# A change to a kernel

A Trainium2 kernel in Tile for eight cores. Each change is traced through the code before it is run; then its result is given, and at the end why.

## The inputs

From the reference program:

~~~python
kernel_name = 'mk_recurrent_d1_jaxref_r8_34bced'
_drawn_inputs = setup_float32
def setup_float32(seed: int=0):
    np.random.seed(seed)
    _w = jnp.asarray
    def _L0_attn_setup():
        import jax, jax.numpy as jnp
        import numpy as np
        HIDDEN = 256
        KEY = 256
        EPS = 1e-05
        key = jax.random.key(0)
        k1, k2, k3 = jax.random.split(key, 3)
        B, S = (4, 256)
        x = jax.random.normal(k1, (B, S, HIDDEN), dtype=jnp.float32)
        bq = 1.0 / np.sqrt(HIDDEN)
        qkv = jax.random.uniform(k2, (HIDDEN, KEY * 3), minval=-bq, maxval=bq, dtype=jnp.float32)
        bo = 1.0 / np.sqrt(KEY)
        o_proj = jax.random.uniform(k3, (KEY, HIDDEN), minval=-bo, maxval=bo, dtype=jnp.float32)
        gamma = jnp.ones((HIDDEN,), dtype=jnp.float32)
        beta = jnp.zeros((HIDDEN,), dtype=jnp.float32)
        return {'x': x, 'qkv': qkv, 'o_proj': o_proj, 'gamma': gamma, 'beta': beta}
    _L0_attn_in = _L0_attn_setup()
    def _L0_ffn_setup():
        import jax, jax.numpy as jnp
        import numpy as np
        B, S, H = (2, 64, 256)
        E, I, K = (64, 176, 6)
        NS = 2
        SH_I = I * NS
        key = jax.random.key(0)
        ks = jax.random.split(key, 6)
        s = 0.02
        return {'hidden_states': jax.random.normal(ks[0], (B, S, H), jnp.float32), 'gate_w': jax.random.normal(ks[1], (E, H), jnp.float32) * s, 'experts_w1': jax.random.normal(ks[2], (E, I, H), jnp.float32) * s, 'experts_w2': jax.random.normal(ks[3], (E, H, I), jnp.float32) * s, 'shared_gate_up': jax.random.normal(ks[4], (2 * SH_I, H), jnp.float32) * s, 'shared_down': jax.random.normal(ks[5], (H, SH_I), jnp.float32) * s}
    _L0_ffn_in = _L0_ffn_setup()
    _d = {'L0_attn_x': _L0_attn_in['x'], 'L0_attn_qkv': _L0_attn_in['qkv'], 'L0_attn_o_proj': _L0_attn_in['o_proj'], 'L0_attn_gamma': _L0_attn_in['gamma'], 'L0_attn_beta': _L0_attn_in['beta'], 'L0_ffn_gate_w': _L0_ffn_in['gate_w'], 'L0_ffn_experts_w1': _L0_ffn_in['experts_w1'], 'L0_ffn_experts_w2': _L0_ffn_in['experts_w2'], 'L0_ffn_shared_gate_up': _L0_ffn_in['shared_gate_up'], 'L0_ffn_shared_down': _L0_ffn_in['shared_down']}
    _x0 = _d['L0_attn_x']
    _d['L0_attn_x'] = jax.random.normal(jax.random.fold_in(jax.random.key(0), 1), (8, 256, 256), dtype=_x0.dtype)
    del _x0
    return _d
def setup_float32(seed=0):
    import zlib
    import numpy as np
    out = dict(_drawn_inputs(seed))
    spreads = {'L0_attn_gamma': (1.0, 0.6), 'L0_attn_beta': (0.0, 0.8)}
    factors = {'L0_attn_qkv': 8.0,
     'L0_attn_o_proj': 8.0,
     'L0_ffn_gate_w': 6.305,
     'L0_ffn_experts_w1': 5.911,
     'L0_ffn_experts_w2': 5.885,
     'L0_ffn_shared_gate_up': 5.643,
     'L0_ffn_shared_down': 5.642}
    for name, (base, spread) in spreads.items():
        noise = np.random.default_rng([zlib.crc32(name.encode()), seed]).standard_normal(out[name].shape)
        drawn = base * np.exp(spread * noise) if base else spread * noise
        out[name] = jnp.asarray(drawn.astype(out[name].dtype))
    for name, factor in factors.items():
        out[name] = (out[name] * factor).astype(out[name].dtype)
    return out
def setup_inputs():
    return {k: jnp.asarray(v).astype(jnp.bfloat16) for k, v in setup_float32(0).items()}
~~~

## The kernel

This version passes the check below.

~~~python
import concourse.bass as bass
import concourse.tile as tile
from concourse import mybir
from concourse.libnrt import PhysicalAddress, get_dma_mask_from_physical, logical_to_physical_core_id
from concourse.masks import make_identity
ET = mybir.EngineType
ALU = mybir.AluOpType
AF = mybir.ActivationFunctionType
AX = mybir.AxisListType
def input_shard_spec():
    eight = ("core_a", "core_b", "hbm")
    return {
        "L0_attn_x": (eight, None, None),
    }
def kernel(tc, ins, outs):
    nc = tc.nc
    f32 = mybir.dt.float32
    bf = mybir.dt.bfloat16
    x = ins["L0_attn_x"]
    w1 = ins["L0_ffn_experts_w1"]
    w2 = ins["L0_ffn_experts_w2"]
    sgu = ins["L0_ffn_shared_gate_up"]
    sdn = ins["L0_ffn_shared_down"]
    out = outs[0]
    G = [list(range(8))]
    EPS = 1e-5
    NT = 11
    from contextlib import ExitStack
    C = 48
    NG = C // 16
    with ExitStack() as es:
        sb = es.enter_context(tc.sbuf_pool(name="sb", bufs=1))
        wk = es.enter_context(tc.sbuf_pool(name="wk", bufs=3))
        ps_a = es.enter_context(tc.psum_pool(name="ps_a", bufs=1))
        ps_m = es.enter_context(tc.psum_pool(name="ps_m", bufs=6))
        def bank(shape, dt):
            return ps_m.tile(shape, dt, name="pm")
        xr = [sb.tile([128, 8, C, 2], bf, name=f"xr{j}") for j in range(8)]
        yr = [sb.tile([128, NG, 256], bf, name=f"yr{j}") for j in range(8)]
        oall = [[sb.tile([128, 4, 256], bf, name=f"oall{a}{g}") for g in range(2)] for a in range(2)]
        xo = sb.tile([128, 2, 256], bf, name="xo")
        w1s = sb.tile([128, NT, 256], bf, name="w1s")
        w2s = sb.tile([128, 8, 2, 176], bf, name="w2s")
        w2t = sb.tile([128, 4, 2, 2, 64], bf, name="w2t")
        nc.vector.memset(w2t[:, :, :, :, 48:64], 0.0)
        qkv = sb.tile([128, 2, 768], bf, name="qkv")
        wo = sb.tile([128, 2, 256], bf, name="wo")
        gts = sb.tile([64, 256], bf, name="gts")
        gam = sb.tile([128, 2], bf, name="gam")
        bet = sb.tile([128, 2], bf, name="bet")
        sgs = sb.tile([128, 6, 256], bf, name="sgs")
        sds = sb.tile([128, 2, 352], bf, name="sds")
        nc.sync.dma_start(out=xo[:], in_=x[0].rearrange("(a p) h -> p a h", p=128))
        nc.scalar.dma_start(out=gts[:], in_=ins["L0_ffn_gate_w"][:, :])
        pid = nc.sync.partition_id()
        w1f = w1[bass.ds(pid * 8, 8), :, :].flatten_outer_dims()
        nc.sync.dma_start(out=w1s[:], in_=w1f.rearrange("(m p) h -> p m h", p=128))
        nc.scalar.dma_start(out=gam[:], in_=ins["L0_attn_gamma"].rearrange("(a p) -> p a", p=128))
        nc.scalar.dma_start(out=bet[:], in_=ins["L0_attn_beta"].rearrange("(a p) -> p a", p=128))
        nc.sync.dma_start(out=qkv[:], in_=ins["L0_attn_qkv"][:, :].rearrange("(a p) n -> p a n", p=128))
        nc.sync.dma_start(out=w2s[:], in_=w2[bass.ds(pid * 8, 8), :, :].rearrange("e (p q) i -> p e q i", q=2))
        w2p = w2[bass.ds(pid * 8, 8), :, 128:176].rearrange("(t u) (p q) i -> u q p t i", u=2, q=2)
        for u in range(2):
            for q in range(2):
                nc.sync.dma_start(out=w2t[:, :, q, u, 0:48], in_=w2p[u, q])
        for g in range(2):
            nc.sync.dma_start(
                out=sgs[:, 3 * g : 3 * g + 2], in_=sgu[352 * g : 352 * g + 256, :].rearrange("(m p) h -> p m h", p=128)
            )
            nc.sync.dma_start(out=sgs[0:96, 3 * g + 2], in_=sgu[352 * g + 256 : 352 * g + 352, :])
        nc.sync.dma_start(out=sds[:], in_=sdn[:, :].rearrange("(a p) i -> p a i", p=128))
        nc.sync.dma_start(out=wo[:], in_=ins["L0_attn_o_proj"][:, :].rearrange("(a p) n -> p a n", p=128))
        nc.scalar.preload_act_table(AF.Silu)
        nones = sb.tile([128, 128], bf, name="nones")
        nc.vector.memset(nones[:], -1.0)
        acc = [ps_a.tile([128, 256], f32, name=f"acc{a}") for a in range(2)]
        def warm(n):
            for _ in range(n):
                nc.tensor.matmul(acc[0][:, 0:128], lhsT=nones[:], rhs=nones[:], start=True, stop=True)
        warm(17)
        idb = sb.tile([128, 128], bf, name="idb")
        make_identity(nc, idb[:])
        idf = sb.tile([128, 128], f32, name="idf")
        make_identity(nc, idf[:])
        ones = sb.tile([128, 128], bf, name="ones")
        nc.gpsimd.memset(ones[:], 1.0)
        tri = sb.tile([128, 128], bf, name="tri")
        nc.gpsimd.affine_select(
            out=tri[:], in_=ones[:], pattern=[[1, 128]], compare_op=ALU.is_gt, fill=0.0, base=0, channel_multiplier=-1
        )
        low = sb.tile([128, 128], bf, name="low")
        nc.gpsimd.affine_select(
            out=low[:], in_=ones[:], pattern=[[-1, 128]], compare_op=ALU.is_gt, fill=0.0, base=0, channel_multiplier=1
        )
        dup = sb.tile([128, 64], bf, name="dup")
        nc.gpsimd.tensor_tensor(out=dup[:], in0=idb[:, 0:64], in1=idb[:, 64:128], op=ALU.add)
        i32 = mybir.dt.int32
        kv32 = sb.tile([128, 256], i32, name="kv32")
        nc.gpsimd.iota(kv32[0:64], pattern=[[-1, 256]], base=256, channel_multiplier=0)
        nc.gpsimd.iota(kv32[64:128], pattern=[[-128, 2], [1, 128]], base=129, channel_multiplier=0)
        keyv = sb.tile([128, 256], bf, name="keyv")
        mask = sb.tile([128, 2, 2, 64], bf, name="mask")
        xTi = sb.tile([128, 768, 2], bf, name="xTi")
        nc.vector.memset(xTi[:, 0:256], 0.0)
        nc.vector.memset(xTi[:, 512:768], 0.0)
        xTb = xTi[:, 256:512].rearrange("p t h -> p h t")
        lrep = sb.tile([128, NG, 8, 16], bf, name="lrep")
        nc.vector.memset(lrep[:], 0.0)
        cv32 = sb.tile([128, NG], i32, name="cv32")
        nc.gpsimd.iota(cv32[:], pattern=[[64, NG]], base=8, channel_multiplier=1)
        chi = sb.tile([128, 3], f32, name="chi")
        for q in range(2):
            nc.gpsimd.memset(chi[64 * q : 64 * q + 64, 0:1], -8.0 * q)
            nc.gpsimd.memset(chi[64 * q : 64 * q + 64, 1:2], 1.0 - 2 * q)
            nc.gpsimd.memset(chi[64 * q : 64 * q + 64, 2:3], 2 * q - 1.0)
        cc = es.enter_context(
            tc.collective(
                replica_groups=G,
                shared_outs=[t[:] for t in xr] + [t[:] for t in yr] + [t[:] for ts in oall for t in ts],
                sems=14,
            )
        )
        sem = cc.sems
        es.enter_context(tc.manual_schedule(engines={ET.PE, ET.Activation, ET.DVE, ET.Pool}))
        w1T = sb.tile([128, 2, NT * 128 + 16], bf, name="w1T")
        nc.vector.memset(w1T[:, :, NT * 128 :], 0.0)
        w2T = sb.tile([128, 8, 256], bf, name="w2T")
        w2Tt = sb.tile([128, 4, 256], bf, name="w2Tt")
        sgT = sb.tile([128, 2, 704], bf, name="sgT")
        sdT = sb.tile([128, 3, 256], bf, name="sdT")
        def w1_pe(m0):
            k = min(4, NT - m0)
            p = bank([128, 2, 4, 128], bf)
            for hh in range(2):
                for m in range(k):
                    nc.tensor.transpose(p[:, hh, m], w1s[:, m0 + m, 128 * hh : 128 * hh + 128], idb[:])
            return m0, k, p
        def w1_ev(mkp, copy):
            m0, k, p = mkp
            copy(out=w1T[:, :, 128 * m0 : 128 * (m0 + k)].rearrange("p a (m i) -> p a m i", i=128), in_=p[:, :, 0:k])
        def w2_go(j, copy):
            p = bank([128, 4, 256], bf)
            for e in range(4):
                for q in range(2):
                    nc.tensor.transpose(p[:, e, 128 * q : 128 * q + 128], w2s[:, j + e, q, 0:128], idb[:])
            copy(out=w2T[:, j : j + 4], in_=p[:])
        def w2_tail(copy):
            p = bank([128, 4, 256], bf)
            for t in range(4):
                for q in range(2):
                    nc.tensor.transpose(p[:, t, 128 * q : 128 * q + 128], w2t[:, t, q].rearrange("p u i -> p (u i)"), idb[:])
            copy(out=w2Tt[:], in_=p[:])
        gT = sb.tile([128, 2, 64], bf, name="gT")
        gs = sb.tile([128, 64], f32, name="gs")
        cv = sb.tile([128, NG + 2], f32, name="cv")
        sel = sb.tile([128, 8, 16, 8], bf, name="sel")
        xn = sb.tile([128, 2, 256], f32, name="xn")
        xnb = sb.tile([128, 2, 256], bf, name="xnb")
        xn2 = sb.tile([128, 2, 256], f32, name="xn2")
        xoT = sb.tile([128, 2, 256], bf, name="xoT")
        mhalf = sb.tile([128, 2, 2], f32, name="mhalf")
        nc.vector.memset(mhalf[:], -0.5)
        mv = sb.tile([128, 2, 2], f32, name="mv")
        rr = sb.tile([128, 8, 2], f32, name="rr")
        m8 = sb.tile([128, 2, 8], f32, name="m8")
        nm = sb.tile([128, 2, 4], f32, name="nm")
        lg = sb.tile([128, 2, 64], f32, name="lg")
        th = sb.tile([128, 2, 64], f32, name="th")
        dn = sb.tile([128, 2, 64], f32, name="dn")
        em = sb.tile([128, 2, 64], f32, name="em")
        pc = sb.tile([128, 2, 128], bf, name="pc")
        posm = pc[:, :, 0:64]
        cb = pc[:, :, 64:128]
        pcT = sb.tile([128, 256], bf, name="pcT")
        key = sb.tile([128, 256], bf, name="key")
        lst = sb.tile([128, C // 2], bf, name="lst")
        idx = sb.tile([128, 8, 8, NG], mybir.dt.uint16, name="idx")
        px = bank([128, 2, 256], bf)
        for a in range(2):
            for hh in range(2):
                nc.tensor.transpose(px[:, hh, 128 * a : 128 * a + 128], xo[:, a, 128 * hh : 128 * hh + 128], idb[:])
        nc.scalar.copy(out=xoT[:], in_=px[:])
        warm(4)
        pg = bank([128, 2, 64], bf)
        for hh in range(2):
            nc.tensor.transpose(pg[:, hh], gts[:, 128 * hh : 128 * hh + 128], idb[0:64, 0:64])
        nc.scalar.copy(
            out=gT[:].rearrange("p h (j r) -> p h j r", r=8), in_=pg[:].rearrange("p h (r j) -> p h j r", j=8)
        )
        pgs = bank([128, 64], f32)
        for hh in range(2):
            nc.tensor.matmul(pgs[:], lhsT=ones[:], rhs=gT[:, hh], start=hh == 0, stop=hh == 1)
        nc.scalar.copy(out=gs[:], in_=pgs[:])
        for a in range(2):
            st = wk.tile([128, 6], f32, name="st")
            nc.vector.bn_stats(out=st[:], in_=xo[:, a])
            nc.vector.bn_aggr(out=mv[:, a], in_=st[:])
        nc.vector.tensor_scalar(out=rr[:, 6], in0=mv[:, :, 1], scalar1=EPS, scalar2=None, op0=ALU.add)
        nc.vector.tensor_scalar(out=rr[:, 7], in0=mv[:, :, 1], scalar1=1.0 + EPS, scalar2=EPS * EPS, op0=ALU.mult, op1=ALU.add)
        nc.vector.tensor_scalar(out=rr[:, 4], in0=mv[:, :, 0], scalar1=-1.0, scalar2=None, op0=ALU.mult)
        nc.gpsimd.tensor_tensor(out=rr[:, 0:2], in0=rr[:, 6:8], in1=mhalf[:], op=ALU.pow)
        nc.gpsimd.tensor_tensor(out=rr[:, 2], in0=rr[:, 4], in1=rr[:, 1], op=ALU.mult)
        nc.gpsimd.tensor_tensor(out=rr[:, 5], in0=rr[:, 4], in1=rr[:, 0], op=ALU.mult)
        nc.vector.tensor_copy(out=keyv[:], in_=kv32[:])
        g32 = sb.tile([128, 4], f32, name="g32")
        cmask = sb.tile([128, 256], f32, name="cmask")
        nc.gpsimd.tensor_copy(
            out=sel[:], in_=dup[:].rearrange("p (j r) -> p j r", r=8).unsqueeze(2).to_broadcast([128, 8, 16, 8])
        )
        pls = []
        for a in range(2):
            pl = bank([128, 64], f32)
            for hh in range(2):
                nc.tensor.matmul(pl[:], lhsT=xoT[:, hh, 128 * a : 128 * a + 128], rhs=gT[:, hh], start=hh == 0, stop=hh == 1)
            pls.append(pl)
        for a in range(2):
            nc.vector.scalar_tensor_tensor(
                out=lg[:, a], in0=gs[:], scalar=rr[:, 4, a : a + 1], in1=pls[a][:], op0=ALU.mult, op1=ALU.add
            )
        warm(10)
        for a in range(2):
            nc.vector.max(out=m8[:, a], in_=lg[:, a])
        maskf = mask[:].rearrange("p s q e -> p (s q) e")
        for a in range(2):
            nc.vector.tensor_scalar(
                out=maskf[:, 1:3] if a else maskf[:, 0:4:3], in0=lg[:, a].unsqueeze(1).to_broadcast([128, 2, 64]), scalar1=m8[:, a, 5:6], scalar2=None, op0=ALU.is_ge
            )
        nc.gpsimd.tensor_copy(out=g32[:, 0:2], in_=gam[:])
        nc.gpsimd.tensor_copy(out=g32[:, 2:4], in_=bet[:])
        nc.gpsimd.memset(cmask[:], 0.0)
        nc.gpsimd.affine_select(
            out=cmask[:], in_=cmask[:], pattern=[[-1, 256]], compare_op=ALU.is_ge, fill=-1e30, base=128, channel_multiplier=1
        )
        pk = bank([128, 2, 128], bf)
        for a in range(2):
            nc.tensor.transpose(pk[:, a], mask[:, a].rearrange("p q e -> p (q e)"), idb[:])
        warm(12)
        def keys(a):
            h = slice(128 * a, 128 * a + 128)
            nc.vector.tensor_tensor(out=key[:, h], in0=pk[:, a], in1=keyv[:, h], op=ALU.mult)
        keys(0)
        tiny = [
            lambda: keys(1),
            lambda: nc.vector.tensor_scalar(out=rr[:, 6], in0=rr[:, 0], scalar1=0.5, scalar2=None, op0=ALU.mult),
            lambda: nc.vector.scalar_tensor_tensor(
                out=nm[:, :, 0], in0=m8[:, :, 0], scalar=-1.0, in1=rr[:, 6], op0=ALU.mult, op1=ALU.mult
            ),
        ]
        for n in range(NG):
            o = lst[:, 8 * n : 8 * n + 8]
            k = key[:, 0:128] if n < 2 else key[:]
            nc.vector.max(out=o, in_=k)
            if tiny:
                tiny.pop(0)()
            if n < NG - 1:
                nc.vector.match_replace(out=k, in_to_replace=o, in_values=k, imm_value=0.0)
        def lists():
            for q, (m, d) in enumerate(((-2.0, 514.0), (2.0, 0.0))):
                nc.vector.tensor_scalar(
                    out=lrep[64 * q : 64 * q + 64, :, :, 8 * q : 8 * q + 8],
                    in0=lst[64 * q : 64 * q + 64].rearrange("p (g l) -> p g l", l=8).unsqueeze(2).to_broadcast([64, NG, 8, 8]),
                    scalar1=m, scalar2=d, op0=ALU.mult, op1=ALU.add,
                )
        def lists_t():
            p = bank([128, NG, 64], f32)
            for g in range(NG):
                nc.tensor.matmul(p[:, g], lhsT=lrep[:, g].rearrange("p k l -> p (k l)"), rhs=dup[:], start=True, stop=True)
            nc.vector.tensor_copy(out=idx[:].rearrange("p j r g -> p g (j r)"), in_=p[:])
            nc.vector.tensor_scalar(out=cv32[:], in0=cv32[:], scalar1=3, scalar2=None, op0=ALU.logical_shift_right)
            nc.vector.tensor_scalar(out=cv[:, 0:NG], in0=cv32[:], scalar1=chi[:, 0:1], scalar2=None, op0=ALU.add)
            nc.vector.tensor_scalar(out=cv[:, NG : NG + 2], in0=chi[:, 1:3], scalar1=cv[:, 2:3], scalar2=None, op0=ALU.mult)
        sl = sb.tile([128, 2, 2, 64], f32, name="sl")
        def positions():
            pp = bank([128, 3, 2, 64], f32)
            m = (mask[:, 0, 0], mask[:, 1, 0])
            for a in range(2):
                nc.tensor.matmul(pp[:, 0, a], lhsT=(tri, low)[a][:], rhs=m[a], start=True, stop=True)
                nc.tensor.matmul(pp[:, 1, a], lhsT=ones[:], rhs=m[a], start=True, stop=True)
                nc.tensor.matmul(pp[:, 2, a], lhsT=ones[:], rhs=m[1 - a], start=True, stop=True)
            nc.vector.tensor_scalar(out=sl[:, 0], in0=pp[:, 2], scalar1=16.0, scalar2=1.0, op0=ALU.max, op1=ALU.add)
            nc.vector.tensor_tensor(out=sl[:, 1], in0=sl[:, 0], in1=pp[:, 1], op=ALU.add)
            nc.vector.scalar_tensor_tensor(
                out=sl[:, 0], in0=pp[:, 0], scalar=C // 2 - 0.5, in1=sl[:, 1], op0=ALU.is_gt, op1=ALU.mult
            )
            nc.vector.scalar_tensor_tensor(out=sl[:, 1], in0=pp[:, 0], scalar=1.0, in1=sl[:, 0], op0=ALU.add, op1=ALU.subtract)
            nc.vector.tensor_tensor(out=posm, in0=sl[:, 1], in1=mask[:, :, 0], op=ALU.mult)
        def tanhs():
            for a in range(2):
                nc.scalar.activation(out=th[:, a], in_=lg[:, a], func=AF.Tanh, scale=rr[:, 6, a : a + 1], bias=nm[:, a, 0:1])
        def weights0():
            nc.vector.tensor_scalar(out=dn[:], in0=th[:], scalar1=-1.0, scalar2=1.0, op0=ALU.mult, op1=ALU.add)
            nc.vector.reciprocal(out=dn[:], in_=dn[:])
        def weights1():
            nc.vector.scalar_tensor_tensor(out=th[:], in0=th[:], scalar=1.0, in1=dn[:], op0=ALU.add, op1=ALU.mult)
            for a in range(2):
                nc.vector.scalar_tensor_tensor(
                    out=em[:, a], in0=th[:, a], scalar=1.0, in1=mask[:, a, 0], op0=ALU.mult, op1=ALU.mult, accum_out=nm[:, a, 1:2]
                )
        def weights2():
            nc.vector.reciprocal(out=nm[:, :, 2], in_=nm[:, :, 1])
            for a in range(2):
                nc.vector.tensor_scalar(out=cb[:, a], in0=em[:, a], scalar1=nm[:, a, 2:3], scalar2=None, op0=ALU.mult)
        def weights3():
            p = bank([128, 2, 128], bf)
            for a in range(2):
                nc.tensor.transpose(p[:, a], pc[:, a], idb[:])
            nc.scalar.copy(out=pcT[:], in_=p[:].rearrange("p a t -> p (a t)"))
        f32r = mybir.dt.float32r
        xa = sb.tile([128, 2, 256], f32r, name="xa")
        qkvr = sb.tile([128, 2, 768], f32r, name="qkvr")
        qk = sb.tile([128, 2, 2, 256], f32r, name="qk")
        v = sb.tile([128, 2, 256], bf, name="v")
        pr = sb.tile([128, 2, 256], bf, name="pr")
        rs = sb.tile([128, 2], f32, name="rs")
        ri = sb.tile([128, 2], f32, name="ri")
        pT = sb.tile([128, 2, 256], bf, name="pT")
        oT = sb.tile([128, 2, 256], bf, name="oT")
        sa = sb.tile([128, 2, 256], f32, name="sa")
        def attn_x0():
            for a in range(2):
                nc.scalar.activation(
                    out=xn2[:, a], in_=xo[:, a], func=AF.Identity, scale=rr[:, 1, a : a + 1], bias=rr[:, 2, a : a + 1]
                )
        def xn_32():
            for a in range(2):
                nc.gpsimd.tensor_scalar(
                    out=xn[:, a], in0=xo[:, a], scalar1=rr[:, 0, a : a + 1], scalar2=rr[:, 5, a : a + 1], op0=ALU.mult, op1=ALU.add
                )
        def attn_x1():
            for hh in range(2):
                pt = bank([128, 256], f32)
                for a in range(2):
                    nc.tensor.transpose(pt[:, 128 * a : 128 * a + 128], xn2[:, a, 128 * hh : 128 * hh + 128], idf[:])
                nc.scalar.activation(
                    out=xa[:, hh], in_=pt[:], func=AF.Identity, scale=g32[:, hh : hh + 1], bias=g32[:, 2 + hh : 3 + hh]
                )
        def attn_x2():
            for hh in range(2):
                nc.gpsimd.tensor_copy(out=qkvr[:, hh], in_=qkv[:, hh])
        def attn_qk(j):
            p = bank([128, 2, 256], f32)
            for kt in range(2):
                for hh in range(2):
                    c0 = 256 * j + 128 * kt
                    nc.tensor.matmul(p[:, kt], lhsT=qkvr[:, hh, c0 : c0 + 128], rhs=xa[:, hh], start=hh == 0, stop=hh == 1)
            nc.scalar.copy(out=qk[:, j], in_=p[:])
        def attn_v():
            p = bank([128, 2, 256], f32)
            for a in range(2):
                for hh in range(2):
                    nc.tensor.matmul(
                        p[:, a], lhsT=xa[:, hh, 128 * a : 128 * a + 128], rhs=qkvr[:, hh, 512:768], start=hh == 0, stop=hh == 1
                    )
            nc.scalar.copy(out=v[:], in_=p[:])
        def attn_s():
            for a in range(2):
                n = 128 * (a + 1)
                p = bank([128, 256], f32)
                for kt in range(2):
                    nc.tensor.matmul(
                        p[:, 0:n], lhsT=qk[:, 0, kt, 128 * a : 128 * a + 128], rhs=qk[:, 1, kt, 0:n], start=kt == 0, stop=kt == 1
                    )
                sc = sb.tile([128, 256], f32, name=f"sc{a}")
                mx = sb.tile([128, 2], f32, name=f"mx{a}")
                nc.vector.tensor_tensor(out=sc[:, 0:n], in0=p[:, 0:n], in1=cmask[:, 256 - n : 256], op=ALU.add)
                nc.vector.tensor_reduce(out=mx[:, 0:1], in_=sc[:, 0:n], axis=AX.X, op=ALU.max)
                nc.vector.tensor_scalar(out=mx[:, 1:2], in0=mx[:, 0:1], scalar1=-0.03125, scalar2=None, op0=ALU.mult)
                sc_.append((sc, mx))
        def attn_t():
            for a, (sc, mx) in enumerate(sc_):
                n = 128 * (a + 1)
                nc.scalar.activation(out=sc[:, 0:n], in_=sc[:, 0:n], func=AF.Tanh, bias=mx[:, 1:2], scale=0.03125)
        de = sb.tile([128, 2, 256], f32, name="de")
        def attn_e(a, step):
            n = 128 * (a + 1)
            sc = sc_[a][0]
            if step < 2:
                d = de[:, a, 128 * step : 128 * step + 128]
                nc.vector.tensor_scalar(
                    out=d, in0=sc[:, 128 * step : 128 * step + 128], scalar1=-1.0, scalar2=1.0, op0=ALU.mult, op1=ALU.add
                )
                nc.vector.reciprocal(out=d, in_=d)
            else:
                nc.vector.scalar_tensor_tensor(
                    out=pr[:, a, 0:n], in0=sc[:, 0:n], scalar=1.0, in1=de[:, a, 0:n], op0=ALU.add, op1=ALU.mult,
                    accum_out=rs[:, a : a + 1],
                )
        def attn_p():
            for a in range(2):
                pq = bank([128, 2, 128], bf)
                for b in range(a + 1):
                    nc.tensor.transpose(pq[:, b], pr[:, a, 128 * b : 128 * b + 128], idb[:])
                nc.scalar.copy(out=pT[:, 0 : a + 1, 128 * a : 128 * a + 128], in_=pq[:, 0 : a + 1])
        def attn_o():
            p = bank([128, 2, 256], f32)
            for kt in range(2):
                for a in range(2):
                    for b in range(a + 1):
                        nc.tensor.matmul(
                            p[:, kt, 128 * a : 128 * a + 128],
                            lhsT=v[:, b, 128 * kt : 128 * kt + 128],
                            rhs=pT[:, b, 128 * a : 128 * a + 128],
                            start=b == 0,
                            stop=b == a,
                        )
            nc.scalar.copy(out=oT[:], in_=p[:])
        def attn_w():
            nc.vector.reciprocal(out=ri[:], in_=rs[:])
            p = bank([128, 2, 256], f32)
            for a in range(2):
                for kt in range(2):
                    nc.tensor.matmul(p[:, a], lhsT=oT[:, kt, 128 * a : 128 * a + 128], rhs=wo[:, kt], start=kt == 0, stop=kt == 1)
            for a in range(2):
                nc.vector.scalar_tensor_tensor(
                    out=sa[:, a], in0=p[:, a], scalar=ri[:, a : a + 1], in1=xn[:, a], op0=ALU.mult, op1=ALU.add
                )
        hsT = sb.tile([128, 3, 256], bf, name="hsT")
        def shared_t(g, copy):
            p = bank([128, 2, 352], bf)
            for hh in range(2):
                for m in range(3):
                    n = 128 if m < 2 else 96
                    nc.tensor.transpose(p[:, hh, 128 * m : 128 * m + n], sgs[0:n, 3 * g + m, 128 * hh : 128 * hh + 128], idb[0:n, 0:n])
            copy(out=sgT[:, :, 352 * g : 352 * g + 352], in_=p[:])
        def shared_td(copy):
            p = bank([128, 3, 256], bf)
            for m in range(3):
                n = 128 if m < 2 else 96
                for hh in range(2):
                    nc.tensor.transpose(p[0:n, m, 128 * hh : 128 * hh + 128], sds[:, hh, 128 * m : 128 * m + n], idb[:])
            for o, i in ((sdT[:, 0:2], p[:, 0:2]), (sdT[0:96, 2:3], p[0:96, 2:3])):
                copy(
                    out=o.rearrange("p m (q h) -> p m q h", q=2), in_=i.rearrange("p m (h q) -> p m q h", q=2)
                )
        def shared_u(m):
            n = 128 if m < 2 else 96
            p = bank([128, 2, 256], f32)
            for g in range(2):
                for hh in range(2):
                    c0 = 352 * g + 128 * m
                    nc.tensor.matmul(p[0:n, g], lhsT=sgT[:, hh, c0 : c0 + n], rhs=xTb[:, hh], start=hh == 0, stop=hh == 1)
            sg = wk.tile([128, 256], f32, name="sg")
            nc.scalar.activation(out=sg[0:n], in_=p[0:n, 0], func=AF.Silu)
            nc.vector.tensor_tensor(out=hsT[0:n, m], in0=sg[0:n], in1=p[0:n, 1], op=ALU.mult)
        def shared_d(a, stop=False):
            for m in range(3):
                n = 128 if m < 2 else 96
                nc.tensor.matmul(
                    acc[a][:], lhsT=hsT[0:n, m, 128 * a : 128 * a + 128], rhs=sdT[0:n, m], start=False, stop=stop and m == 2
                )
        swT = []
        hds, hdt, pds = {}, {}, {}
        def dispatch(j):
            xs = wk.tile([128, 8 * C, 2], bf, name="xs")
            nc.gpsimd.indirect_copy(
                out=xs[:], data=xTi[:, 255:513], idxs=idx[:, j].rearrange("p r g -> p (r g)"), i_know_this_is_slow=True
            )
            inc = cc.remote_dma_broadcast_einops(
                xr[j][:].rearrange("p r c h -> p r (c h)"),
                xs[:].rearrange("p (r c) h -> p r (c h)", r=8),
                remote_sem=sem[min(j, 4)],
                rearrange="R p S f -> S p R f",
            )
            return inc
        def turn(t):
            w = wk.tile([128, 2, 2, 256], bf, name="cbr", bufs=2)
            ps = [bank([128, 2, 256], f32) for _ in range(2)]
            for u in range(2):
                for s in range(2):
                    h = slice(64 * s, 64 * s + 64)
                    nc.tensor.matmul(
                        ps[s][:, u], lhsT=sel[h, 2 * t + u].rearrange("p c r -> p (c r)"), rhs=pcT[h], start=True, stop=True
                    )
            for s in range(2):
                nc.scalar.copy(out=w[:, s], in_=ps[s][:])
            o = wk.tile([128, NG, 2, 256], bf, name="swT", bufs=2)
            for g in range(2):
                nc.vector.tensor_scalar(out=o[:, g], in0=w[:, 0], scalar1=cv[:, g : g + 1], scalar2=None, op0=ALU.is_equal)
            for a in range(2):
                h = slice(128 * a, 128 * a + 128)
                nc.vector.tensor_scalar(
                    out=o[:, 2, :, h], in0=w[:, 0, :, h], scalar1=cv[:, NG + a : NG + a + 1], scalar2=None, op0=ALU.is_equal
                )
            nc.vector.tensor_tensor(out=o[:], in0=o[:], in1=w[:, 1].unsqueeze(1).to_broadcast([128, NG, 2, 256]), op=ALU.mult)
            swT.append(o)
        def up_main(j):
            p = bank([128, 8, C], f32)
            for hh in range(2):
                c0 = 176 * j
                nc.tensor.matmul(p[:], lhsT=w1T[:, hh, c0 : c0 + 128], rhs=xr[j][:, :, :, hh], start=hh == 0, stop=hh == 1)
            hd = wk.tile([128, NG, 8, 16], bf, name="hd", bufs=4)
            nc.scalar.activation(
                out=hd[:].rearrange("p g r c -> p r g c"), in_=p[:].rearrange("p r (g c) -> p r g c", c=16), func=AF.Silu
            )
            hds[j] = hd
        def up_tail(t):
            p = bank([128, 8, C], f32)
            for hh in range(2):
                for u in range(2):
                    j = 2 * t + u
                    c0 = 176 * j + 128
                    nc.tensor.matmul(
                        p[64 * u : 64 * u + 64], lhsT=w1T[:, hh, c0 : c0 + 64], rhs=xr[j][:, :, :, hh], start=hh == 0, stop=hh == 1
                    )
            hd = wk.tile([128, NG, 8, 16], bf, name="hdt", bufs=2)
            nc.scalar.activation(
                out=hd[:].rearrange("p g r c -> p r g c"), in_=p[:].rearrange("p r (g c) -> p r g c", c=16), func=AF.Silu
            )
            hdt[t] = hd
        def down_main(t):
            for j in (2 * t, 2 * t + 1):
                pds[j] = (bank([128, 2, 256], f32), bank([128, 1, 256], f32))
                for g in range(NG):
                    nc.tensor.matmul(
                        pds[j][g // 2][:, g % 2],
                        lhsT=hds[j][:, g].rearrange("p r c -> p (r c)"),
                        rhs=w2T[:, j],
                        start=g % 2 == 0,
                        stop=False,
                    )
        def down_tail(t):
            for g in range(NG):
                for u in range(2):
                    h = slice(64 * u, 64 * u + 48)
                    nc.tensor.matmul(
                        pds[2 * t + u][g // 2][:, g % 2],
                        lhsT=hdt[t][h, g].rearrange("p r c -> p (r c)"),
                        rhs=w2Tt[h, t],
                        start=False,
                        stop=g > 0,
                    )
        def ysem(j):
            return sem[5 + j // 2 + (j == 7)]
        def send(j, c0, c1):
            ys = wk.tile([128, NG, 256], bf, name="ys")
            c0(out=ys[:, 0:2], in_=pds[j][0][:])
            c1(out=ys[:, 2:3], in_=pds[j][1][:])
            inc = cc.remote_dma_broadcast_einops(
                yr[j][:].rearrange("p g h -> p (g h)"),
                ys[:].rearrange("p g h -> p (g h)"),
                remote_sem=ysem(j),
                rearrange="R (S c) f -> S (c R) f",
            )
            if j > 5:
                cc.wait_inc(ysem(j), inc, acquire=[yr[j][:]])
            elif j % 2:
                cc.wait_inc(ysem(j), 2 * inc, acquire=[yr[j - 1][:], yr[j][:]])
        def combine(j):
            for g in range(2):
                for a in range(2):
                    h = slice(64 * a, 64 * a + 64)
                    nc.tensor.matmul(
                        acc[a][:], lhsT=swT[j // 2][h, g, j % 2, 128 * a : 128 * a + 128], rhs=yr[j][h, g], start=j + g == 0, stop=False
                    )
        def combine_rest(j, a, stop=False):
            nc.tensor.matmul(
                acc[a][:], lhsT=swT[j // 2][:, 2, j % 2, 128 * a : 128 * a + 128], rhs=yr[j][:, 2], start=False, stop=stop
            )
        cnt = sb.tile([128, 66], mybir.dt.int32, name="cnt")
        ovc = sb.tile([128, 2, 64], f32, name="ovc")
        def count():
            p = bank([128, 64], f32)
            for a in range(2):
                nc.tensor.matmul(p[:], lhsT=ones[:], rhs=mask[:, a, 0], start=a == 0, stop=a == 1)
            nc.vector.tensor_copy(
                out=cnt[:, 0:64].rearrange("p (r j) -> p j r", j=8), in_=p[:].rearrange("p (j r) -> p j r", r=8)
            )
            nc.vector.tensor_reduce(out=cnt[:, 64:65], in_=p[:], axis=AX.X, op=ALU.max)
        def overflow():
            most = nc.values_load(cnt[0:1, 64:65], min_val=0, max_val=256)
            with tc.If(most > C):
                for a in range(2):
                    nc.vector.scalar_tensor_tensor(
                        out=ovc[:, a].rearrange("p (r j) -> p j r", j=8),
                        in0=posm[:, a].rearrange("p (j r) -> p j r", r=8),
                        scalar=-(C // 2 + 0.5),
                        in1=cb[:, a].rearrange("p (j r) -> p j r", r=8),
                        op0=ALU.is_lt,
                        op1=ALU.mult,
                    )
                ov = sb.tile([128, 2, 256], f32, name="ov")
                nc.vector.memset(ov[:], 0.0)
                w1x = sb.tile([88, 2, 256], bf, name="w1x")
                w2x = sb.tile([128, 2, 176], bf, name="w2x")
                w1y = sb.tile([128, 2, 2, 88], bf, name="w1y")
                w2y = sb.tile([88, 2, 256], bf, name="w2y")
                hx = sb.tile([88, 2, 256], bf, name="hx")
                with tc.For_i(0, 64, 1) as e:
                    here = nc.values_load(cnt[0:1, bass.ds(e, 1)], min_val=0, max_val=256)
                    with tc.If(here > C):
                        nc.sync.dma_start(out=w1x[:], in_=w1[bass.ds(e, 1), :, :].rearrange("o (m i) h -> i (o m) h", m=2))
                        nc.sync.dma_start(out=w2x[:], in_=w2[bass.ds(e, 1), :, :].rearrange("o (p q) i -> p (o q) i", q=2))
                        p = bank([128, 2, 2, 88], bf)
                        for hh in range(2):
                            for mi in range(2):
                                nc.tensor.transpose(p[:, hh, mi], w1x[:, mi, 128 * hh : 128 * hh + 128], idb[0:88, 0:88])
                        nc.vector.tensor_copy(out=w1y[:], in_=p[:])
                        p = bank([88, 2, 256], bf)
                        for mi in range(2):
                            for q in range(2):
                                nc.tensor.transpose(p[:, mi, 128 * q : 128 * q + 128], w2x[:, q, 88 * mi : 88 * mi + 88], idb[:])
                        nc.vector.tensor_copy(out=w2y[:], in_=p[:])
                        p = bank([88, 2, 256], f32)
                        for mi in range(2):
                            for hh in range(2):
                                nc.tensor.matmul(p[:, mi], lhsT=w1y[:, hh, mi], rhs=xTb[:, hh], start=hh == 0, stop=hh == 1)
                        nc.scalar.activation(out=hx[:], in_=p[:], func=AF.Silu)
                        p = bank([128, 2, 256], f32)
                        for a in range(2):
                            for mi in range(2):
                                nc.tensor.matmul(
                                    p[:, a], lhsT=hx[:, mi, 128 * a : 128 * a + 128], rhs=w2y[:, mi], start=mi == 0, stop=mi == 1
                                )
                        for a in range(2):
                            nc.vector.scalar_tensor_tensor(
                                out=ov[:, a], in0=p[:, a], scalar=ovc[:, a, bass.ds(e, 1)], in1=ov[:, a], op0=ALU.mult, op1=ALU.add
                            )
                ovb = sb.tile([128, 2, 2, 256], bf, name="ovb")
                nc.vector.tensor_copy(out=ovb[:, 0], in_=ov[:])
                nc.vector.tensor_tensor(out=ovb[:, 1], in0=ov[:], in1=ovb[:, 0], op=ALU.subtract)
                for a in range(2):
                    for s in range(2):
                        nc.tensor.matmul(acc[a][:], lhsT=idb[:], rhs=ovb[:, s, a], start=False, stop=False)
        sc_ = []
        attn_x0()
        for a in range(2):
            nc.scalar.activation(out=xnb[:, a], in_=xo[:, a], func=AF.Identity, scale=rr[:, 0, a : a + 1], bias=rr[:, 5, a : a + 1])
        attn_x1()
        warm(10)
        attn_x2()
        px = bank([128, 2, 256], bf)
        for a in range(2):
            for hh in range(2):
                nc.tensor.transpose(px[:, hh, 128 * a : 128 * a + 128], xnb[:, a, 128 * hh : 128 * hh + 128], idb[:])
        nc.scalar.copy(out=xTb, in_=px[:])
        g0 = w1_pe(0)
        lists()
        g4 = w1_pe(4)
        tanhs()
        w1_ev(g0, nc.scalar.copy)
        warm(3)
        lists_t()
        for j in range(8):
            inc = dispatch(j)
            if j < 4:
                cc.wait_inc(sem[j], inc, acquire=[xr[j][:]])
        cc.wait_inc(sem[4], 4 * inc, acquire=[t[:] for t in xr[4:8]])
        w1_ev(g4, nc.vector.tensor_copy)
        weights0()
        attn_qk(0)
        attn_qk(1)
        dcopy, acopy = nc.vector.tensor_copy, nc.scalar.copy
        w2_go(0, acopy)
        w2_tail(dcopy)
        positions()
        up_main(0)
        attn_s()
        attn_v()
        weights1()
        weights2()
        up_main(1)
        up_tail(0)
        w2_go(4, acopy)
        fill = {
            0: [lambda: w1_ev(w1_pe(8), acopy), lambda: attn_e(1, 0)],
            1: [lambda: attn_e(1, 1), lambda: attn_e(1, 2), lambda: shared_t(0, acopy), lambda: shared_t(1, acopy), count],
            2: [lambda: shared_td(acopy), lambda: shared_u(0), lambda: shared_u(1), lambda: shared_u(2), attn_p],
        }
        for t in range(4):
            if t < 3:
                up_main(2 * t + 2)
            if t == 0:
                weights3()
                attn_t()
                attn_e(0, 0)
                attn_e(0, 2)
            if t < 3:
                up_main(2 * t + 3)
            down_main(t)
            if t < 3:
                up_tail(t + 1)
            down_tail(t)
            for j in (2 * t, 2 * t + 1):
                send(j, acopy, dcopy if t < 3 else acopy)
            if t == 1:
                xn_32()
            if t == 3:
                turn(3)
                attn_o()
            for j in (2 * t - 2, 2 * t - 1):
                if t >= 1:
                    combine(j)
                    combine_rest(j, 0)
                    if t < 3:
                        combine_rest(j, 1)
            for f in fill.get(t, []):
                f()
            if t < 3:
                turn(t)
        overflow()
        attn_w()
        shared_d(0)
        for j in (6, 7):
            combine(j)
            combine_rest(j, 0, stop=j == 7)
        for j in (4, 5, 6, 7):
            combine_rest(j, 1)
        shared_d(1, stop=True)
        obs = []
        for a in range(2):
            gg = wk.tile([128, 256], f32, name="gg", bufs=2)
            ob = wk.tile([128, 256], bf, name="ob", bufs=2)
            nc.scalar.activation(
                out=gg[:].rearrange("p (h q) -> p q h", q=2), in_=acc[a][:].rearrange("p (q h) -> p q h", q=2), func=AF.Silu
            )
            nc.vector.tensor_tensor(out=gg[:], in0=gg[:], in1=sa[:, a], op=ALU.mult)
            nc.vector.tensor_tensor(out=ob[:], in0=gg[:], in1=xo[:, a], op=ALU.add)
            obs.append(ob)
        def phys(arm, r):
            return logical_to_physical_core_id(arm.logical - arm.logical % 8 + r, arm.node_id_4)
        order = ((0, 0), (0, 1), (1, 0), (1, 1))
        for arm in tc.SwitchCoreId([ET.Pool], n=128):
            r = arm.logical % 8
            tgt = phys(arm, 0)
            pa = PhysicalAddress.from_phys(tgt, node_id=arm.node_id_4)
            mask_ = get_dma_mask_from_physical(int(arm) % 128, tgt)
            for a in range(2):
                cc.remote_dma(
                    oall[a][r // 4][:, r % 4, :], obs[a][:], remote_sem=sem[10 + 2 * a + r // 4], pid=pa.pnc, routing_id=pa.rid, dma_engine_mask=mask_
                )
            if r == 0:
                for a, g in order:
                    n = sum(bin(get_dma_mask_from_physical(phys(arm, 4 * g + q), tgt)).count("1") for q in range(4))
                    cc.wait_inc(sem[10 + 2 * a + g], n, acquire=[oall[a][g][:]])
        with tc.If(pid == 0):
            for a, g in order:
                nc.sync.dma_start(
                    out=out[4 * g : 4 * g + 4, 128 * a : 128 * a + 128, :].rearrange("r t h -> t r h"), in_=oall[a][g][:]
                )
~~~

## The check

Each version is built for the chip and then run in the instruction-level simulator with its race detector on. The run must end, and the outputs must be finite and agree with the reference within bounds. A version can fail by a data race, a semaphore race, a deadlock, NaN or inf, wrong values, a read of memory that it has not written, or a refusal by the build. The simulator fills memory that was never written with NaN and refuses most reads of bytes that still belong to an earlier tile. Tile gives a tile its slot at its first write; tiles of one tag take their slots in the order in which the code first writes them, while other ready work may be reordered; a deadlock over slots is found when the kernel is built.

## Change 1, to the kernel above

~~~diff
--- before.py
+++ after.py
@@ -36,7 +36,7 @@
         def bank(shape, dt):
             return ps_m.tile(shape, dt, name="pm")
         xr = [sb.tile([128, 8, C, 2], bf, name=f"xr{j}") for j in range(8)]
-        yr = [sb.tile([128, NG, 256], bf, name=f"yr{j}") for j in range(8)]
+        yr = [sb.tile([128, 2, NG, 256], bf, name=f"yr{t}") for t in range(4)]
         oall = [[sb.tile([128, 4, 256], bf, name=f"oall{a}{g}") for g in range(2)] for a in range(2)]
         xo = sb.tile([128, 2, 256], bf, name="xo")
         w1s = sb.tile([128, NT, 256], bf, name="w1s")
@@ -473,7 +473,7 @@
                     )
             for s in range(2):
                 nc.scalar.copy(out=w[:, s], in_=ps[s][:])
-            o = wk.tile([128, NG, 2, 256], bf, name="swT", bufs=2)
+            o = wk.tile([128, NG, 2, 256], bf, name="swT", bufs=4)
             for g in range(2):
                 nc.vector.tensor_scalar(out=o[:, g], in0=w[:, 0], scalar1=cv[:, g : g + 1], scalar2=None, op0=ALU.is_equal)
             for a in range(2):
@@ -507,54 +507,61 @@
                 out=hd[:].rearrange("p g r c -> p r g c"), in_=p[:].rearrange("p r (g c) -> p r g c", c=16), func=AF.Silu
             )
             hdt[t] = hd
+        def down_out(t, u, g):
+            return pds[t][u][:, g] if g < 2 else pds[t][2][:, u]
         def down_main(t):
-            for j in (2 * t, 2 * t + 1):
-                pds[j] = (bank([128, 2, 256], f32), bank([128, 1, 256], f32))
+            pds[t] = [bank([128, 2, 256], f32) for _ in range(3)]
+            for u in range(2):
                 for g in range(NG):
                     nc.tensor.matmul(
-                        pds[j][g // 2][:, g % 2],
-                        lhsT=hds[j][:, g].rearrange("p r c -> p (r c)"),
-                        rhs=w2T[:, j],
-                        start=g % 2 == 0,
+                        down_out(t, u, g),
+                        lhsT=hds[2 * t + u][:, g].rearrange("p r c -> p (r c)"),
+                        rhs=w2T[:, 2 * t + u],
+                        start=g == 0 or (g, u) == (2, 0),
                         stop=False,
                     )
         def down_tail(t):
-            for g in range(NG):
-                for u in range(2):
-                    h = slice(64 * u, 64 * u + 48)
-                    nc.tensor.matmul(
-                        pds[2 * t + u][g // 2][:, g % 2],
-                        lhsT=hdt[t][h, g].rearrange("p r c -> p (r c)"),
-                        rhs=w2Tt[h, t],
-                        start=False,
-                        stop=g > 0,
-                    )
-        def ysem(j):
-            return sem[5 + j // 2 + (j == 7)]
-        def send(j, c0, c1):
-            ys = wk.tile([128, NG, 256], bf, name="ys")
-            c0(out=ys[:, 0:2], in_=pds[j][0][:])
-            c1(out=ys[:, 2:3], in_=pds[j][1][:])
+            for u, g in ((0, 0), (1, 0), (0, 2), (1, 1), (0, 1), (1, 2)):
+                h = slice(64 * u, 64 * u + 48)
+                nc.tensor.matmul(
+                    down_out(t, u, g),
+                    lhsT=hdt[t][h, g].rearrange("p r c -> p (r c)"),
+                    rhs=w2Tt[h, t],
+                    start=False,
+                    stop=g == 1 or (g, u) == (2, 1),
+                )
+        def give(t, us, ys):
             inc = cc.remote_dma_broadcast_einops(
-                yr[j][:].rearrange("p g h -> p (g h)"),
-                ys[:].rearrange("p g h -> p (g h)"),
-                remote_sem=ysem(j),
+                yr[t][:, us].rearrange("p u g h -> p (u g h)"),
+                ys[:, us].rearrange("p u g h -> p (u g h)"),
+                remote_sem=sem[5 + t + us.start],
                 rearrange="R (S c) f -> S (c R) f",
             )
-            if j > 5:
-                cc.wait_inc(ysem(j), inc, acquire=[yr[j][:]])
-            elif j % 2:
-                cc.wait_inc(ysem(j), 2 * inc, acquire=[yr[j - 1][:], yr[j][:]])
+            cc.wait_inc(sem[5 + t + us.start], inc, acquire=[yr[t][:, us]])
+        def send(t):
+            ys = wk.tile([128, 2, NG, 256], bf, name="ys", bufs=2)
+            p = pds[t]
+            acopy(out=ys[:, 0, 0:2], in_=p[0][:])
+            if t < 3:
+                dcopy(out=ys[:, 1, 0:2], in_=p[1][:])
+                acopy(out=ys[:, :, 2], in_=p[2][:])
+                give(t, slice(0, 2), ys)
+            else:
+                dcopy(out=ys[:, 0, 2], in_=p[2][:, 0])
+                give(t, slice(0, 1), ys)
+                acopy(out=ys[:, 1, 0:2], in_=p[1][:])
+                dcopy(out=ys[:, 1, 2], in_=p[2][:, 1])
+                give(t, slice(1, 2), ys)
         def combine(j):
             for g in range(2):
                 for a in range(2):
                     h = slice(64 * a, 64 * a + 64)
                     nc.tensor.matmul(
-                        acc[a][:], lhsT=swT[j // 2][h, g, j % 2, 128 * a : 128 * a + 128], rhs=yr[j][h, g], start=j + g == 0, stop=False
+                        acc[a][:], lhsT=swT[j // 2][h, g, j % 2, 128 * a : 128 * a + 128], rhs=yr[j // 2][h, j % 2, g], start=j + g == 0, stop=False
                     )
         def combine_rest(j, a, stop=False):
             nc.tensor.matmul(
-                acc[a][:], lhsT=swT[j // 2][:, 2, j % 2, 128 * a : 128 * a + 128], rhs=yr[j][:, 2], start=False, stop=stop
+                acc[a][:], lhsT=swT[j // 2][:, 2, j % 2, 128 * a : 128 * a + 128], rhs=yr[j // 2][:, j % 2, 2], start=False, stop=stop
             )
         cnt = sb.tile([128, 66], mybir.dt.int32, name="cnt")
         ovc = sb.tile([128, 2, 64], f32, name="ovc")
@@ -621,6 +628,7 @@
                 for a in range(2):
                     for s in range(2):
                         nc.tensor.matmul(acc[a][:], lhsT=idb[:], rhs=ovb[:, s, a], start=False, stop=False)
+        dcopy, acopy = nc.vector.tensor_copy, nc.scalar.copy
         sc_ = []
         attn_x0()
         for a in range(2):
@@ -649,61 +657,73 @@
         weights0()
         attn_qk(0)
         attn_qk(1)
-        dcopy, acopy = nc.vector.tensor_copy, nc.scalar.copy
         w2_go(0, acopy)
         w2_tail(dcopy)
         positions()
+        shared_t(0, acopy)
         up_main(0)
         attn_s()
         attn_v()
+        up_main(1)
+        w1_ev(w1_pe(8), dcopy)
+        up_tail(0)
         weights1()
         weights2()
-        up_main(1)
-        up_tail(0)
+        up_main(2)
+        down_main(0)
+        weights3()
+        up_main(3)
+        attn_t()
+        down_tail(0)
+        send(0)
+        attn_e(0, 0)
+        attn_e(0, 2)
+        up_tail(1)
         w2_go(4, acopy)
-        fill = {
-            0: [lambda: w1_ev(w1_pe(8), acopy), lambda: attn_e(1, 0)],
-            1: [lambda: attn_e(1, 1), lambda: attn_e(1, 2), lambda: shared_t(0, acopy), lambda: shared_t(1, acopy), count],
-            2: [lambda: shared_td(acopy), lambda: shared_u(0), lambda: shared_u(1), lambda: shared_u(2), attn_p],
-        }
-        for t in range(4):
-            if t < 3:
-                up_main(2 * t + 2)
-            if t == 0:
-                weights3()
-                attn_t()
-                attn_e(0, 0)
-                attn_e(0, 2)
-            if t < 3:
-                up_main(2 * t + 3)
-            down_main(t)
-            if t < 3:
-                up_tail(t + 1)
-            down_tail(t)
-            for j in (2 * t, 2 * t + 1):
-                send(j, acopy, dcopy if t < 3 else acopy)
-            if t == 1:
-                xn_32()
-            if t == 3:
-                turn(3)
-                attn_o()
-            for j in (2 * t - 2, 2 * t - 1):
-                if t >= 1:
-                    combine(j)
-                    combine_rest(j, 0)
-                    if t < 3:
-                        combine_rest(j, 1)
-            for f in fill.get(t, []):
-                f()
-            if t < 3:
-                turn(t)
+        up_main(4)
+        down_main(1)
+        up_main(5)
+        down_tail(1)
+        send(1)
+        attn_e(1, 0)
+        up_tail(2)
+        turn(0)
+        up_main(6)
+        down_main(2)
+        up_main(7)
+        down_tail(2)
+        send(2)
+        attn_e(1, 1)
+        attn_e(1, 2)
+        up_tail(3)
+        shared_t(1, acopy)
+        down_main(3)
+        down_tail(3)
+        send(3)
+        turn(1)
+        xn_32()
+        shared_td(acopy)
+        count()
+        attn_p()
+        combine(0)
+        combine(1)
+        for m in range(3):
+            shared_u(m)
+        turn(2)
+        attn_o()
+        combine(2)
+        combine(3)
+        turn(3)
         overflow()
         attn_w()
+        combine(4)
+        combine(5)
         shared_d(0)
-        for j in (6, 7):
-            combine(j)
+        combine(6)
+        combine(7)
+        for j in range(8):
             combine_rest(j, 0, stop=j == 7)
-        for j in (4, 5, 6, 7):
+        for j in range(8):
             combine_rest(j, 1)
         shared_d(1, stop=True)
         obs = []
~~~

### Trace

1. Hunks in order.
 - `yr` goes from eight `[128, NG, 256]` tiles to four `[128, 2, NG, 256]` tiles.
 - Tag `swT` goes from `bufs=2` to 4.
 - `down_out` is new. `down_main` takes three banks per pair, and bank 2 holds group 2 of both experts.
 - `down_tail` gets a fixed order and new `stop` flags.
 - `ysem` is replaced by `sem[5 + t + us.start]`. `give` and `send(t)` replace `send(j)`, and tag `ys` becomes `[128, 2, NG, 256]`, `bufs=2`.
 - `combine` and `combine_rest` index `yr[j // 2][..., j % 2, ...]`.
 - `dcopy, acopy` is bound earlier.
 - The loop over `t` and the table `fill` become a straight list, and all `combine_rest` calls move to the end.

2. Space. `yr` stays at 12288 B per partition. `swT` adds 2 x 3072 = 6144 B. `ys` goes from 3 x 1536 to 2 x 3072, which is +1536 B. The largest residents (`xr` 12288, `oall` 8192, `w1s` and `w2s` 5632 each, `w1T` 5696) leave the total far below about 208 KiB. PSUM stays at 2 + 6 banks.

3. Written bits in `down_main`. Are the unstarted columns overwritten or accumulated onto old data? For u=0, g=0 starts bank 0, g=1 does not start, and g=2 starts bank 2. For u=1, g=0 starts bank 1, g=1 does not, and (g,u)=(2,1) does not. The Trainium skill's PSUM page says a first matmul clears the bits of the whole 2 KiB bank over the quadrants it writes, and that a later matmul without the flag overwrites where a bit is clear. All outputs have 128 partitions. Bank 2 columns 256..511 are therefore clear when (1,2) arrives, so it overwrites. The start in bank 2 precedes both of its groups, so no partial sum is lost.

4. `down_tail` runs (0,0) bank 0, (1,0) bank 1, (0,2) bank 2, (1,1) bank 1, (0,1) bank 0, (1,2) bank 2. Each of the six outputs appears once. The last write to each bank carries `stop`: (0,1), (1,1) and (1,2).

5. Row tiles: can two of them write bank 2 together? u=0 contracts rows 0..47 and u=1 rows 64..111. The PSUM page warns that different row tiles writing one bank at once collide. Only bank 2 has both: (0,2) in third place and (1,2) in sixth. Between them stands (0,1), which uses the same rows as (0,2) and must stream through them after it. The TensorE page says matmuls start and end in program order, so (1,2) starts no earlier than (0,1), hence after (0,2) has streamed. With 256 columns each, the two are not adjacent streams. Drain overlap at that boundary is not quantified, so this closes with a small remainder. Against the full-row `down_main`, any tail shares rows and serializes.

6. Slots of tag `pm`, six. Is there a point with more than six tiles written and not yet read out in program order? `down_main(0)` holds 3, `weights3` makes 4 and its copy frees one, `up_main(3)` makes 4 and its Silu frees one, and `send(0)` frees 3. Pair 1: 3 held plus `up_main(5)` is 4. Pair 2 is the same with `up_main(7)`. Pair 3 holds 3 only. `turn` holds 2 with no pair open. The maximum is 4. The first-write order bank 0, 2, 1 differs from the `tile()` order, but slots come at the first write. No cycle.

7. Other tags. `hd`, four slots: before `down_main(0)` tiles 0, 1, 2 are live; before `down_main(1)` 2, 3, 4; before `down_main(2)` 4, 5, 6; before `down_main(3)` 6, 7. `hdt`: one is live at a time. `swT`: four tiles, all held until the final `combine_rest` calls, with four slots. `ys`: send(2) reuses the slot of send(0), and that slot's DMA was issued well before.

8. Semaphores. Whole pairs t=0, 1, 2 use 5, 6, 7. For t=3, `us.start` 0 gives 8 and 1 gives 9. Each index carries one broadcast and one wait for `inc`, so no wait can be met by another transfer. Indices 10..13 stay with the gather and 0..4 with dispatch. Removed waits: `2 * inc` for two sends is replaced by one `inc` for one double-sized send.

9. Transfer shapes. `yr[t][:, 0:2]` and `ys[:, 0:2]` flatten to [128, 1536]; the half slices flatten to [128, 768] contiguous. The rearrange still splits 128 partitions into 8 x 16. Acquires cover slice 0:1 and 1:2 of `yr[3]` separately, and `combine(6)`, `combine(7)` read exactly those.

10. `send` engines. For t<3, ACT reads p[0], DVE p[1], ACT p[2]: different banks. For t=3, DVE reads both halves of p[2] and ACT reads p[0] and p[1]. Shapes [128,2,256] agree for `ys[:, :, 2]`. Each slice of `ys` is written before `give` sends it.

11. Moved producers.
 - `up_main(5)` ends at column 1008 of `w1T`; `up_tail(2)` and `up_main(6)` need columns up to 1072 and 1184, and `w1_pe(8)` is evacuated before `up_tail(0)`.
 - `w2_go(4)` precedes `down_main(2)`.
 - `weights1`, `weights2`, `weights3` precede `turn(0)`.
 - `attn_t` precedes `attn_e`; `attn_e(1,2)` precedes `attn_p`, and `attn_p` precedes `attn_o`.
 - `xn_32` precedes `attn_w`, and `count` precedes `overflow`.
 - Both `shared_t` calls and `shared_td` precede `shared_u` and `shared_d`.
 - Every entry of `fill` reappears once.

12. Accumulators. `combine(0)` starts both `acc` banks after every `warm`. Each `combine` keeps rows 0..63 on `acc[0]` and 64..127 on `acc[1]`; the remaining writers use K=96 or 128 and share rows with their neighbours. `turn(0)` to `turn(3)` append `swT` in order, each before its `combine`. All eight `combine_rest` calls per half occur; `acc[0]` ends with j=7 and `stop`, `acc[1]` with `shared_d(1, stop=True)`. The sums have the same terms.

13. Weighing. No certain fault appears. The riskiest new access is bank 2 written by both row tiles in `down_tail`; the order with `(0, 1)` between `(0, 2)` and `(1, 2)` closes it, with a data race as the remaining possibility. The forecast is a pass.

Verdict before the run: it passes the check (chance of passing: 80 in 100).

### Result

The version failed with a data race.

~~~text
concourse.bass_interp.WorkerRaceCondition: Worker process crashed during simulation: 1 (exit code 1), 2 (exit code 1), 3 (exit code 1), 4 (exit code 1), 5 (exit code 1), 6 (exit code 1), 7 (exit code 1), 8 (exit code 1)
Worker 1 raised bass_rust.PsumBankConflict: PSUM bank conflict (core 0): PE WRITE(pm_555) and the earlier PE WRITE(pm_555) both use PSUM bank 2, partitions 0-31, and nothing orders them: the earlier instruction is PE instruction #320 and engine PE is only synchronized with PE instructions through #290. PSUM collision: two Tensor Engine matmuls from different row tiles (stationary operands at SBUF partitions 0 and 64, tiling mode 64x128) write the same PSUM bank quadrant (partitions 0-127 and 0-127) without ordering. The PE array runs different row tiles of one tiling mode concurrently; on trn2 [cut]
Prior Instruction I-575 :  PE Matmult out=[dt.float32@pm_555_set:[[512, 128], [1, 256]]] in=[dt.bfloat16@w2Tt_220_set:[[1024, 48], [1, 256]], dt.bfloat16@hdt_540_set+256:[[384, 48], [1, 128]]] start_tensor_calc=False stop_tensor_calc=False tile_size=(64, 128) tile_position=(0, 0) ldweights=False  layer=timed_kernel
Current Instruction I-578 :  PE Matmult out=[dt.float32@pm_555_set+256:[[512, 128], [1, 256]]] in=[dt.bfloat16@w2Tt_220_set+65536:[[1024, 48], [1, 256]], dt.bfloat16@hdt_540_set+24832:[[384, 48], [1, 128]]] start_tensor_calc=False stop_tensor_calc=True tile_size=(64, 128) tile_position=(64, 0) ldweights=False  update:S[PE_88]++1 layer=timed_kernel
Prior Instruction Traceback:
File "kernel.py", line 677, in kernel
down_tail(0)
File "kernel.py", line 526, in down_tail
nc.tensor.matmul(
~~~

## Why change 1 failed

Another version passed the same check. Against the failing version:

~~~diff
--- before.py
+++ after.py
@@ -508,28 +508,28 @@
             )
             hdt[t] = hd
         def down_out(t, u, g):
-            return pds[t][u][:, g] if g < 2 else pds[t][2][:, u]
+            return pds[t][u][:, g] if g < 2 else acc[u][:]
         def down_main(t):
-            pds[t] = [bank([128, 2, 256], f32) for _ in range(3)]
-            for u in range(2):
-                for g in range(NG):
+            pds[t] = [bank([128, 2, 256], f32) for _ in range(2)]
+            for u, g in ((0, 0), (0, 1), (1, 0), (1, 1), (0, 2), (1, 2)):
+                nc.tensor.matmul(
+                    down_out(t, u, g),
+                    lhsT=hds[2 * t + u][:, g].rearrange("p r c -> p (r c)"),
+                    rhs=w2T[:, 2 * t + u],
+                    start=g != 1,
+                    stop=False,
+                )
+        def down_tail(t):
+            for g in range(NG):
+                for u in range(2):
+                    h = slice(64 * u, 64 * u + 48)
                     nc.tensor.matmul(
                         down_out(t, u, g),
-                        lhsT=hds[2 * t + u][:, g].rearrange("p r c -> p (r c)"),
-                        rhs=w2T[:, 2 * t + u],
-                        start=g == 0 or (g, u) == (2, 0),
-                        stop=False,
+                        lhsT=hdt[t][h, g].rearrange("p r c -> p (r c)"),
+                        rhs=w2Tt[h, t],
+                        start=False,
+                        stop=g > 0,
                     )
-        def down_tail(t):
-            for u, g in ((0, 0), (1, 0), (0, 2), (1, 1), (0, 1), (1, 2)):
-                h = slice(64 * u, 64 * u + 48)
-                nc.tensor.matmul(
-                    down_out(t, u, g),
-                    lhsT=hdt[t][h, g].rearrange("p r c -> p (r c)"),
-                    rhs=w2Tt[h, t],
-                    start=False,
-                    stop=g == 1 or (g, u) == (2, 1),
-                )
         def give(t, us, ys):
             inc = cc.remote_dma_broadcast_einops(
                 yr[t][:, us].rearrange("p u g h -> p (u g h)"),
@@ -542,16 +542,12 @@
             ys = wk.tile([128, 2, NG, 256], bf, name="ys", bufs=2)
             p = pds[t]
             acopy(out=ys[:, 0, 0:2], in_=p[0][:])
-            if t < 3:
-                dcopy(out=ys[:, 1, 0:2], in_=p[1][:])
-                acopy(out=ys[:, :, 2], in_=p[2][:])
-                give(t, slice(0, 2), ys)
-            else:
-                dcopy(out=ys[:, 0, 2], in_=p[2][:, 0])
+            dcopy(out=ys[:, 0, 2], in_=acc[0][:])
+            if t == 3:
                 give(t, slice(0, 1), ys)
-                acopy(out=ys[:, 1, 0:2], in_=p[1][:])
-                dcopy(out=ys[:, 1, 2], in_=p[2][:, 1])
-                give(t, slice(1, 2), ys)
+            dcopy(out=ys[:, 1, 0:2], in_=p[1][:])
+            acopy(out=ys[:, 1, 2], in_=acc[1][:])
+            give(t, slice(t // 3, 2), ys)
         def combine(j):
             for g in range(2):
                 for a in range(2):
~~~

`down_out` returns `pds[t][2][:, u]` for group 2, so one PSUM tile holds group 2 of both experts. `down_tail` contracts `h = slice(64 * u, 64 * u + 48)`, which puts u=0 in row tile 0 and u=1 in row tile 64. In the order `((0, 0), (1, 0), (0, 2), (1, 1), (0, 1), (1, 2))`, the third and sixth matmuls write that bank. They are I-575 at (0, 0) and I-578 at (64, 0), three ids apart; the second output starts at `+256`. PE is synchronized with itself only through #290, and the earlier write is #320, so nothing orders the pair.

The deciding rule is in the message and on the Trainium skill's PSUM page: different row tiles of one tiling mode run concurrently, and software must order their writes to one bank. A queue position is no such order.

In the repair, `else acc[u][:]` gives each u its own bank for group 2, and `send` reads `acc[0]` and `acc[1]`. No bank then sees both row tiles within a `down_tail`, which cures the fault. The passing kernel was protected by separate `pds[j]` banks per expert.

On a chip the page describes collisions or wrong sums for such writes. With `(0, 1)` between the two, whether they overlap is not run and no page settles it.

The trace in hindsight. Step 5 went wrong. It found the exact pair, `(0, 2)` and `(1, 2)` in bank 2, and quoted the page's warning, then closed it because `(0, 1)` "must stream through them after it" and because matmuls start and end in program order. Start order does not show that `(0, 2)` has finished writing when `(1, 2)` begins: the TensorE page says the drain of one matmul overlaps the fill of the next, and `(1, 2)` may run beside `(0, 1)` in other rows. The step itself left drain overlap as "a small remainder", which already denied closure, and step 13 again said that the order closes it while naming a data race as the remaining possibility. The printed `h` slices and `pds[t][2][:, u]` sufficed.

Step 7 is loose: it rests the `ys` reuse on a DMA being "issued", but issue is not completion; Tile's wait before the slot is rewritten carries that. The byte counts, slot maxima and semaphore indices of steps 2, 6 and 8 recount correctly. Step 2's list of the largest residents is incomplete: it leaves out the four `swT` tiles (12288 B) and `qkvr` (6144 B), which does not change its conclusion.

To carry over. When packing PSUM outputs into a shared bank, list the row tile of every partial-row matmul that writes it; two different row tiles of one tiling mode that write the same bank quadrant need a real ordering between them, and intervening matmuls of the same row tiles in the queue, as here, did not supply one for the detector.
